# A change to a kernel

A Trainium2 kernel in raw Bass. Each change is traced through the code before it is run; then its result is given, and at the end why.

## The inputs

The reference program's inputs, by name, type and shape:

~~~text
x: float32 [4, 512, 128, 64]
L0_conv_ln_attn_g: float32 [8192]
L0_conv_ln_attn_b: float32 [8192]
L0_conv_ln_freq_g: float32 [8192]
L0_conv_ln_freq_b: float32 [8192]
L0_conv_ln_time_g: float32 [8192]
L0_conv_ln_time_b: float32 [8192]
L0_conv_Wk: float32 [8192, 64]
L0_conv_Wv: float32 [8192, 64]
L0_conv_Wr: float32 [8192, 64]
L0_conv_Wo: float32 [64, 8192]
L0_conv_w_decay: float32 [64]
L0_conv_freq_W: float32 [64, 64, 3]
L0_conv_freq_b: float32 [64]
L0_conv_time_W: float32 [8192, 1, 3]
L0_conv_time_b: float32 [8192]
L0_conv_time_ln_g: float32 [8192]
L0_conv_time_ln_b: float32 [8192]
L0_conv_ffn_W1: float32 [64, 256]
L0_conv_ffn_b1: float32 [256]
L0_conv_ffn_W2: float32 [256, 64]
L0_conv_ffn_b2: float32 [64]
L1_conv_ln_attn_g: float32 [8192]
L1_conv_ln_attn_b: float32 [8192]
L1_conv_ln_freq_g: float32 [8192]
L1_conv_ln_freq_b: float32 [8192]
L1_conv_ln_time_g: float32 [8192]
L1_conv_ln_time_b: float32 [8192]
L1_conv_Wk: float32 [8192, 64]
L1_conv_Wv: float32 [8192, 64]
L1_conv_Wr: float32 [8192, 64]
L1_conv_Wo: float32 [64, 8192]
L1_conv_w_decay: float32 [64]
L1_conv_freq_W: float32 [64, 64, 3]
L1_conv_freq_b: float32 [64]
L1_conv_time_W: float32 [8192, 1, 3]
L1_conv_time_b: float32 [8192]
L1_conv_time_ln_g: float32 [8192]
L1_conv_time_ln_b: float32 [8192]
L1_conv_ffn_W1: float32 [64, 256]
L1_conv_ffn_b1: float32 [256]
L1_conv_ffn_W2: float32 [256, 64]
L1_conv_ffn_b2: float32 [64]
~~~

## The kernel

This version passes the check below. Parts that the changes do not touch are left out, as marked.

~~~python
import concourse.bass as bass
from concourse import mybir
from contextlib import ExitStack
F32 = mybir.dt.float32
F32R = mybir.dt.float32r
ALU = mybir.AluOpType
ACT = mybir.ActivationFunctionType
P = 128
LAYERS = 2
BATCH, TIME, FREQ, HID = 4, 512, 128, 64
D = FREQ * HID
STATE = 64
CH = D // P
T = 128
TPB = TIME // T
TILES = BATCH * TPB
GC = 8
NG = CH // GC
HC = GC // 2
NH = CH // HC
NU = 2 * NH
PARTS = 3
QC = 16
NQ = CH // QC
ZS = NG + 1
EPS = 1e-5
LN_PER_TILE = 4
LN_PER_LAYER = 2 + TILES * LN_PER_TILE
PREP = 17
CHAIN_B = 25
CHAIN_BATCH = 1 + TPB * (51 + CHAIN_B)
CHAIN_LAYER = CHAIN_B + BATCH * CHAIN_BATCH
(G2, B2, G4, B4) = range(4)
(B1, G1, ONE, G3, B3, TB, W0, W1, W2) = range(9)
def build(nc, x_in, out, weights):
    x_mid = nc.dram_tensor("x_mid_dram", [TILES, P, CH, T], F32).ap()
    sources, targets = [x_in, x_mid], [x_mid, out]
    with ExitStack() as ctx:
        def sb(name, shape, dtype=F32):
            return ctx.enter_context(nc.sbuf_tensor(name, shape, dtype))
        def ps(name, shape):
            return ctx.enter_context(nc.psum_tensor(name, shape, F32))
        def sem(name):
            return ctx.enter_context(nc.semaphore(name))
        xt = sb("xt", [P, CH, T + 1])
        xa = [sb(f"xa{i}", [P, QC, T + 1]) for i in range(2)]
        to = sb("to", [P, CH + 2, T + 1])
        w_proj = sb("w_proj", [P, CH, 4 * STATE])
        w_out = sb("w_out", [P, CH // 2, P])
        z = sb("z", [P, 2, GC, T])
        mid = sb("mid", [P, 2, 2, HC * T])
        vec = sb("vec", [P, 4, CH])
        tap = sb("tap", [P, 4, CH])
        head0 = sb("head0", [P, CH, 2])
        head = sb("head", [P, CH, 2])
        w_up = sb("w_up", [P, 4 * HID])
        w_up_hi = sb("w_up_hi", [P, 4 * HID], F32R)
# ... lines 58 to 62 left out
        cols = sb("cols", [P, 8])
        ident = sb("ident", [P, P])
        ones = sb("ones", [P, P])
# ... lines 66 to 71 left out
        gram_wo = sb("gram_wo", [STATE, 2 * STATE])
        carry = sb("carry", [STATE, 1])
        sr = sb("sr", [P, 2 * T])
        kv = sb("kv", [P, T])
        states = sb("states", [STATE, T])
        wox = sb("wox", [P, T])
# ... lines 78 to 81 left out
        vecp = z[:, 0, 0:HC + 1, :].rearrange("p a (b c) -> p (a b) c", c=CH)
        pa = ps("pa", [P, 512])
        pg = ps("pg", [P, 512])
        pf = ps("pf", [P, 2, 2, 512])
        py = ps("py", [P, 2, 512])
        attn_ps, conv_ps = pf[:, 0], pf[:, 1]
        tap_ps = pf.rearrange("p s a (c t) -> p s (a c) t", t=T)
        xt_loaded = [sem(f"xt_loaded{q}") for q in range(NQ)]
        xa_loaded = [sem(f"xa_loaded{i}") for i in range(2)]
        stored = [sem(f"stored{q}") for q in range(NQ)]
        w_loaded = sem("w_loaded")
        ones_set = sem("ones_set")
        w_proj_loaded = [sem(f"w_proj_loaded{q}") for q in range(NQ)]
        consts_set = sem("consts_set")
        zeros_set = sem("zeros_set")
        prep_vec = sem("prep_vec")
        prep_act = sem("prep_act")
        prep_mm = sem("prep_mm")
        proj_done = sem("proj_done")
        var_ready = sem("var_ready")
        rstd_ready = sem("rstd_ready")
# ... lines 103 to 113 left out
        attn_done = sem("attn_done")
        x1_done = sem("x1_done")
# ... lines 116 to 121 left out
        to_done = sem("to_done")
        x3_done = sem("x3_done")
        high_done = sem("high_done")
        low_done = sem("low_done")
        up_done = sem("up_done")
        mid_done = sem("mid_done")
        down_done = sem("down_done")
        x4_done = sem("x4_done")
        block = ctx.enter_context(nc.Block())
        N_W_LOADS = 14
        def tile_loop(eng, body):
            with eng.Fori(0, BATCH) as b:
                for k in range(TPB):
                    body(k, b * TPB + k, b)
        @block.sync
        def _(sp):
            def piece(tensor, n, q):
                if isinstance(n, int):
                    return tensor[n, :, q * QC:(q + 1) * QC, :]
                n, ahead = n
                return tensor[ahead:TILES][bass.ds(n, 1), :, q * QC:(q + 1) * QC, :].rearrange("o p c t -> p (o c) t")
            def load_xa(source, n, q, run):
                if not (isinstance(run, int) and run * NQ + q < 2):
                    sp.wait_ge(proj_done, run * NQ + (q - 1))
                sp.dma_start(xa[q % 2][:, :, 0:T], piece(source, n, q)).then_inc(xa_loaded[q % 2], 16)
            def load_xt(source, n, q):
                sp.dma_start(xt[:, q * QC:(q + 1) * QC, 0:T], piece(source, n, q)).then_inc(xt_loaded[q], 16)
            def tile(source, target, layer, n, own, for_xt, after, after2=None):
                it, run = layer * TILES + n, layer * (TILES + 1) + n
                load_xa(source, after, 2, run + 1)
                load_xa(source, after, 3, run + 1)
                if after2 is not None:
                    load_xa(source, after2, 0, run + 2)
                    load_xa(source, after2, 1, run + 2)
                for q in range(NQ):
                    sp.wait_ge(x4_done, it * NH + (q + 1) * (QC // HC))
                    sp.dma_start(piece(target, own, q), xt[:, q * QC:(q + 1) * QC, 0:T]).then_inc(stored[q], 16)
                    if after2 is not None:
                        sp.wait_ge(stored[q], (it + 1) * 16)
                        load_xt(source, for_xt, q)
            for layer in range(LAYERS):
                w = weights[layer]
                if layer:
                    for q in range(NQ):
                        sp.wait_ge(stored[q], layer * TILES * 16)
                    sp.wait_ge(proj_done, layer * (TILES + 1) * NQ)
                    sp.wait_ge(diag_ready, layer * LN_PER_LAYER)
                n = 0
                for dst, src in [
                    (vec[:, :, :], w["vecs"][:, 0:4]), (vecp[:, 0:ONE], w["vecs"][:, 4:6]), (vecp[:, ONE + 1:W2 + 1], w["vecs"][:, 6:12]), (cols[:, :], w["cols"]),
                    (w_main[0:HID, 0:HID], w["freq_w"][1]), (w_main[HID:P, HID:P], w["freq_w"][1]),
                    (w_main[HID:P, 0:HID], w["freq_w"][2]), (w_main[0:HID, HID:P], w["freq_w"][0]),
                    (w_edge[HID:P, :], w["freq_w"][0]), (w_edge[0:HID, :], w["freq_w"][2]),
                    (w_up[0:HID, :], w["ffn_w1"]), (w_up[HID:P, :], w["ffn_w1"]),
                    (w_down[:, :, :], w["ffn_w2"].rearrange("(k p) n -> p k n", p=P)),
                    (w_out[:, :, :], w["w_out"]),
                ]:
                    sp.dma_start(dst, src).then_inc(w_loaded, 16)
                    n += 1
                assert n == N_W_LOADS
                for q in range(NQ):
                    sp.dma_start(w_proj[:, q * QC:(q + 1) * QC, :],
                                 w["w_proj"][:, q * QC:(q + 1) * QC, :]).then_inc(w_proj_loaded[q], 16)
                source, target, run = sources[layer], targets[layer], layer * (TILES + 1)
                for q in range(2):
                    load_xa(source, 0, q, run)
                for q in range(NQ):
                    load_xt(source, 0, q)
                for q in range(2, NQ):
                    load_xa(source, 0, q, run)
                for q in range(2):
                    load_xa(source, 1, q, run + 1)
                with sp.Fori(0, TILES - 2) as n:
                    tile(source, target, layer, n, (n, 0), (n, 1), (n + 1, 0), (n + 2, 0))
                tile(source, target, layer, TILES - 2, TILES - 2, TILES - 1, TILES - 1, 0)
                tile(source, target, layer, TILES - 1, TILES - 1, None, 0)
            for q in range(NQ):
                sp.wait_ge(stored[q], LAYERS * TILES * 16)
        @block.gpsimd
        def _(pool):
            nc.gpsimd.memset(ident[:, :], 0.0).then_inc(consts_set, 1)
            nc.gpsimd.memset(ones[:, :], 1.0).then_inc(consts_set, 1)
            nc.gpsimd.memset(stat[:, 15:16], -0.5).then_inc(consts_set, 1)
            nc.gpsimd.memset(to[:, 0, 0:T], 0.0).then_inc(consts_set, 1)
            nc.gpsimd.memset(to[:, CH + 1, 0:T], 0.0).then_inc(consts_set, 1)
            nc.gpsimd.memset(to[:, :, T:T + 1], 1.0).then_inc(consts_set, 1)
            nc.gpsimd.memset(xt[:, :, T:T + 1], 1.0).then_inc(consts_set, 1)
            nc.gpsimd.memset(xa[0][:, :, T:T + 1], 1.0).then_inc(consts_set, 1)
            nc.gpsimd.memset(xa[1][:, :, T:T + 1], 1.0).then_inc(consts_set, 1)
            pool.wait_ge(consts_set, 1)
            nc.gpsimd.affine_select(out=ident[:, :], in_=ident[:, :], compare_op=ALU.not_equal, fill=1.0,
                                    base=0, pattern=[[-1, P]], channel_multiplier=1).then_inc(consts_set, 1)
            with pool.Fori(0, LAYERS) as layer:
                def rstd(number):
                    pool.wait_ge(var_ready, number)
                    nc.gpsimd.tensor_tensor(stat[:, 6:7], stat[:, 5:6], stat[:, 15:16], ALU.pow).then_inc(rstd_ready, 1)
                for ln in range(2):
                    rstd(layer * LN_PER_LAYER + (ln + 1))
                with pool.Fori(0, TILES) as n:
                    for ln in range(LN_PER_TILE):
                        rstd(layer * LN_PER_LAYER + n * LN_PER_TILE + (2 + ln + 1))
        N_CONSTS = 10
        @block.scalar
        def _(act):
            def halves(s):
                return [(0, HC, 1), (HC, GC, 2)] if s == 0 else [(0, GC, s + 2)]
            def affine(dst, it, phase, s, scale, bias, also=None, part=None):
                for i0, i1, count in halves(s) if part is None else [(*part, s + 2)]:
                    act.wait_ge(z_ready, (it * 3 + phase) * ZS + count)
                    for i in range(i0, i1):
                        c = GC * s + i
                        last = nc.scalar.activation(dst(i), z[:, s % 2, i, :], ACT.Identity,
                                                    bias=bias[:, c:c + 1], scale=scale[:, c:c + 1])
                        if also is not None:
                            last = also(i)
                    if part is None or i1 == GC:
                        last.then_inc(z_used, 1)
            with act.Fori(0, LAYERS) as layer:
                act.wait_ge(w_loaded, (layer + 1) * (N_W_LOADS * 16))
                nc.scalar.activation(cols[0:STATE, 5:6], cols[0:STATE, 4:5], ACT.Exp).then_inc(prep_act, 1)
                act.wait_ge(prep_act, layer * 2 + 1)
                nc.scalar.activation(cols[0:STATE, 6:7], cols[0:STATE, 5:6], ACT.Exp, scale=-1.0).then_inc(prep_act, 1)
                def gate(ib):
                    act.wait_ge(gate_in, ib + 1)
                    nc.scalar.activation(rr, rr, ACT.Tanh, scale=0.5).then_inc(gate_done, 1)
                gate(layer * (TILES + 1))
                def tile(k, n, b):
                    it = layer * TILES + n
                    for s in range(NG + 2):
                        if s < NG:
                            affine(lambda i: to[:, 1 + GC * s + i, 0:T], it, 0, s, vec[:, G2], vec[:, B2])
                        for j in (2 * s - 3, 2 * s - 2):
                            if 0 <= j < NH:
                                act.wait_ge(conv_done, it * NH + (j + 1))
                                if j >= 2:
                                    act.wait_ge(x2_done, it * NH + (j - 1))
                                nc.scalar.activation(fo[:, j % 2, :], conv_ps[:, j % 2, :], ACT.Gelu_apprx_tanh,
                                                     bias=cols[:, 0:1]).then_inc(fo_done, 1)
                    for s in range(NG):
                        if s >= 2:
                            act.wait_ge(to_done, it * NG + (s - 1))
                        affine(lambda i: to[:, 1 + GC * s + i, 0:T], it, 1, s, tap[:, 2], tap[:, 3],
                               lambda i: nc.scalar.activation(tap_ps[:, s % 2, i, 1:T], z[:, s % 2, i, 0:T - 1],
                                                              ACT.Identity, scale=tap[:, 1, GC * s + i:GC * s + i + 1]))
                        nc.scalar.activation(ulast[:, GC * s:GC * (s + 1), :], z[:, s % 2, :, T - 2:T],
                                             ACT.Identity).then_inc(u_saved, 1)
                    def high(j):
                        act.wait_ge(x3_done, it * ZS + (1 if j == 0 else j // 2 + 2))
                        if j >= PARTS:
                            act.wait_ge(up_done, it * NU + 2 * (j - PARTS + 1))
                        for par in range(2):
                            own = slice(HID * par, HID * (par + 1))
                            nc.scalar.activation(x3_parts[j % PARTS][par][own, :].rearrange("p (c t) -> p c t", t=T),
                                                 xt[own, HC * j:HC * (j + 1), 0:T], ACT.Identity).then_inc(high_done, 1)
                    for s in range(NG + 2):
                        if s < 2:
                            affine(lambda i: z[:, s % 2, i, :], it, 2, s, vec[:, G4], vec[:, B4])
                        if s == 0:
                            high(0)
                            high(1)
                        if s >= 2:
                            for u in range(4 * (s - 2), 4 * (s - 1)):
                                act.wait_ge(up_done, it * NU + (u + 1))
                                if u >= 2:
                                    act.wait_ge(down_done, it * NU + (u - 1))
                                nc.scalar.activation(mid[:, u % 2], pf[:, u % 2], ACT.Gelu_apprx_tanh,
                                                     bias=cols[:, 1 + u % 2:2 + u % 2]).then_inc(mid_done, 1)
                                if u % 2 == 0 and s < NG:
                                    affine(lambda i: z[:, s % 2, i, :], it, 2, s, vec[:, G4], vec[:, B4],
                                           part=(u // 2 % 2 * HC, (u // 2 % 2 + 1) * HC))
                                if u % 2 == 1 and u // 2 + 2 < NH:
                                    high(u // 2 + 2)
                        if s == 4:
                            gate(layer * (TILES + 1) + n + 1)
                tile_loop(act, tile)
        @block.vector
        def _(dve):
            v = nc.vector
            B_STEPS = (1, 5, 7, 8, 10, 12, 14)
            v.memset(sr[:, :], 0.0).then_inc(zeros_set, 1)
            dve.wait_ge(zeros_set, 1)
            dve.wait_ge(consts_set, N_CONSTS)
            with dve.Fori(0, LAYERS) as layer:
                step = [0]
                def prep(ins):
                    step[0] += 1
                    ins.then_inc(prep_vec, 1)
                    if step[0] < PREP:
                        dve.wait_ge(prep_vec, layer * PREP + step[0])
                v.memset(vecp[:, ONE], 1.0).then_inc(ones_set, 1)
                dve.wait_ge(prep_act, layer * 2 + 2)
                dve.wait_ge(prep_mm, layer * 2 + 1)
                prep(v.tensor_tensor(w_proj[:, :, 0:3 * STATE], w_proj[:, :, 0:3 * STATE],
                                     vecp[:, G1].unsqueeze(2).to_broadcast([P, CH, 3 * STATE]), ALU.mult))
                sums = pg[:, 0:8].rearrange("p (m i) -> p i m", i=4)
                prep(v.tensor_copy(proj_const[:, 0:2], sums[:, 0]))
                prep(v.tensor_scalar(proj_const[:, 2:4], sums[:, 1], -1.0, None, ALU.mult))
                prep(v.tensor_copy(wo_sum[STATE:P, :], pg[STATE:P, 4 + 2:4 + 3]))
                dve.wait_ge(prep_mm, layer * 2 + 2)
                for m in range(2):
                    prep(v.tensor_copy(gram_wo[:, m * STATE:(m + 1) * STATE], pf[0:STATE, 0, 0, 0:STATE]))
                prep(v.tensor_copy(w_up_hi[:, :], w_up[:, :]))
                prep(v.tensor_tensor(w_up_lo[:, :], w_up[:, :], w_up_hi[:, :].bitcast(F32), ALU.subtract))
                for k in range(3):
                    prep(v.tensor_tensor(tap[:, k], vecp[:, G3], vecp[:, W0 + k], ALU.mult))
                prep(v.tensor_tensor(tap[:, 3], vecp[:, W0], vecp[:, W1], ALU.add))
                prep(v.scalar_tensor_tensor(out=head0[:, :, 0], in0=tap[:, 3], scalar=-1.0, in1=vecp[:, B3],
                                            op0=ALU.mult, op1=ALU.mult))
                prep(v.scalar_tensor_tensor(out=head0[:, :, 1], in0=vecp[:, W0], scalar=-1.0, in1=vecp[:, B3],
                                            op0=ALU.mult, op1=ALU.mult))
                prep(v.tensor_tensor(tap[:, 3], tap[:, 3], vecp[:, W2], ALU.add))
                prep(v.tensor_tensor(tap[:, 3], tap[:, 3], vecp[:, B3], ALU.mult))
                prep(v.tensor_tensor(tap[:, 3], tap[:, 3], vecp[:, TB], ALU.add))
                assert step[0] == PREP
                MEAN, SQ, NVAR, VAR, RSTD = 0, 1, 4, 5, 6
                def chain_from(start, n_chain):
                    def link(ins, wait=True):
                        n_chain[0] += 1
                        ins.then_inc(chain, 1)
                        if wait:
                            dve.wait_ge(chain, start + n_chain[0])
                        return n_chain[0]
                    return link
                def gram_stats(link, bank, at):
                    link(v.scalar_tensor_tensor(out=bank[:, at:at + T], in0=bank[:, at:at + T], scalar=1.0 / D,
                                                in1=ident[:, :], op0=ALU.mult, op1=ALU.mult,
                                                accum_out=stat[:, SQ:SQ + 1]))
                    link(v.tensor_scalar(stat[:, MEAN:MEAN + 1], bank[:, at + T:at + T + 1], 1.0 / D, None, ALU.mult))
                def stats_to_diag(link, ln):
                    link(v.scalar_tensor_tensor(out=stat[:, NVAR:NVAR + 1], in0=stat[:, MEAN:MEAN + 1],
                                                scalar=stat[:, MEAN:MEAN + 1], in1=stat[:, SQ:SQ + 1],
                                                op0=ALU.mult, op1=ALU.subtract))
                    link(v.tensor_scalar(stat[:, NVAR:NVAR + 1], stat[:, NVAR:NVAR + 1], -1.0, 0.0, ALU.mult, ALU.max))
                    v.tensor_scalar(stat[:, VAR:VAR + 1], stat[:, NVAR:NVAR + 1], EPS, None,
                                    ALU.add).then_inc(var_ready, 1)
                    link(v.tensor_scalar(diag[:, T:2 * T], ident[:, :], stat[:, MEAN:MEAN + 1], None, ALU.mult))
                    dve.wait_ge(rstd_ready, ln + 1)
                    v.tensor_scalar(diag[:, 0:T], ident[:, :], stat[:, RSTD:RSTD + 1], None,
                                    ALU.mult).then_inc(diag_ready, 1)
                def take_rows(link, ln, dst, wait=True):
                    dve.wait_ge(rows_done, ln + 1)
                    link(v.tensor_copy(dst, pg[:, 2 * T:4 * T]), wait)
                def b_segments(link, ib, ln, first):
                    def stats_of_x():
                        dve.wait_ge(proj_done, (ib + 1) * NQ)
                        gram_stats(link, pa, 2 * T)
                        stats_to_diag(link, ln)
                    def gate_input():
                        take_rows(link, ln, rows_b[:, 0:2 * T])
                        mean_rstd = rows_b[:, 2 * T:3 * T]
                        link(v.tensor_tensor(mean_rstd, rows_b[:, 0:T], rows_b[:, T:2 * T], ALU.mult))
                        link(v.tensor_tensor(rr, pa[0:STATE, T:2 * T], rows_b[0:STATE, 0:T], ALU.mult))
                        link(v.scalar_tensor_tensor(out=rr, in0=mean_rstd[0:STATE, :],
                                                    scalar=proj_const[0:STATE, 3:4], in1=rr,
                                                    op0=ALU.mult, op1=ALU.add))
                        v.tensor_scalar(rr, rr, proj_const[0:STATE, 1:2], None, ALU.add).then_inc(gate_in, 1)
                    def scan():
                        mean_rstd = rows_b[:, 2 * T:3 * T]
                        link(v.tensor_tensor(kv[:, :], pa[:, 0:T], rows_b[:, 0:T], ALU.mult))
                        link(v.scalar_tensor_tensor(out=kv[:, :], in0=mean_rstd, scalar=proj_const[:, 2:3],
                                                    in1=kv[:, :], op0=ALU.mult, op1=ALU.add))
                        link(v.tensor_scalar(kv[:, :], kv[:, :], proj_const[:, 0:1], None, ALU.add))
                        link(v.tensor_copy(vlow, kv[STATE:P, :]))
                        link(v.tensor_tensor(vlow, kv[0:STATE, :], vlow, ALU.mult))
                        if first:
                            link(v.memset(carry[:, :], 0.0))
                        else:
                            link(v.tensor_copy(carry[:, :], states[:, T - 1:T]))
                        link(v.tensor_tensor_scan(states[:, :], cols[0:STATE, 6:7].to_broadcast([STATE, T]),
                                                  vlow, carry[:, 0:1], ALU.mult, ALU.add))
                        link(v.tensor_scalar(wox[STATE:P, :], pa[STATE:P, T:2 * T], 2.0, None, ALU.mult))
                    def gated_state():
                        dve.wait_ge(gate_done, ib + 1)
                        link(v.tensor_scalar(rr, rr, 0.5, 0.5, ALU.mult, ALU.add))
                        v.tensor_tensor(sr[0:STATE, 0:T], rr, states[:, :], ALU.mult).then_inc(sr_ready, 1)
                        v.tensor_tensor(sr[STATE:P, T:2 * T], rr, states[:, :], ALU.mult).then_inc(sr_ready, 1)
                    def quadratic():
                        dve.wait_ge(gsr_done, ib + 1)
                        link(v.tensor_tensor(wox[STATE:P, :], pg[STATE:P, 0:T], wox[STATE:P, :], ALU.add))
                        v.tensor_tensor(wox[STATE:P, :], wox[STATE:P, :], sr[STATE:P, T:2 * T],
                                        ALU.mult).then_inc(quad_ready, 1)
                    def stats_of_x1():
                        dve.wait_ge(sums_done, ib + 1)
                        for at in range(2):
                            link(v.scalar_tensor_tensor(out=stat[:, at:at + 1], in0=pg[:, T + at:T + at + 1],
                                                        scalar=1.0 / D, in1=stat[:, at:at + 1],
                                                        op0=ALU.mult, op1=ALU.add))
                        stats_to_diag(link, ln + 1)
                    def rows_of_x1():
                        take_rows(link, ln + 1, rows_b[:, 0:2 * T], False)
                    return [stats_of_x, gate_input, scan, gated_state, quadratic, stats_of_x1, rows_of_x1]
                dve.wait_ge(prep_vec, (layer + 1) * PREP)
                steps = [0]
                for segment in b_segments(chain_from(layer * CHAIN_LAYER, steps), layer * (TILES + 1),
# ... lines 416 to 419 left out
                def tile(k, n, b):
# ... lines 421 to 430 left out
                    def zs(phase, s):
                        return (it * 3 + phase) * ZS + (s + 2)
                    def centre(src, c, s, i0, i1, r):
                        mean = r[:, T:2 * T].unsqueeze(1).to_broadcast([P, i1 - i0, T])
                        return link(v.tensor_tensor(z[:, s % 2, i0:i1], src[:, c:c + i1 - i0, 0:T], mean,
                                                    ALU.subtract), wait=False)
                    def scale(centred, s, i0, i1, r):
                        rstd = r[:, 0:T].unsqueeze(1).to_broadcast([P, i1 - i0, T])
                        dve.wait_ge(chain, start + centred)
                        v.tensor_tensor(z[:, s % 2, i0:i1], z[:, s % 2, i0:i1], rstd, ALU.mult).then_inc(z_ready, 1)
                    def normalise(src, c, s, r):
                        for i0, i1 in ((0, HC), (HC, GC)) if s == 0 else ((0, GC),):
                            scale(centre(src, c + i0, s, i0, i1, r), s, i0, i1, r)
                    for s in range(NG + 3):
                        if s < NG:
                            xg = x[:, GC * s:GC * (s + 1), 0:T]
                            if GC * s % QC == 0:
                                dve.wait_ge(xt_loaded[GC * s // QC], (it + 1) * 16)
                            dve.wait_ge(attn_done, it * NG + (s + 1))
                            v.tensor_tensor(xg, xg, attn_ps.rearrange("p a (c t) -> p (a c) t", t=T),
                                            ALU.add).then_inc(x1_done, 1)
                            dve.wait_ge(x1_done, it * NG + (s + 1))
                            if s >= 2:
                                dve.wait_ge(z_used, zs(0, s - 2))
                            normalise(x, GC * s, s, rows_b)
                        for j in (2 * (s - 1) - 3, 2 * (s - 1) - 2):
                            if 0 <= j < NH:
                                dve.wait_ge(fo_done, it * NH + (j + 1))
# ... lines 459 to 465 left out
                    for s in range(NG + 1):
                        g = s - 1
                        if s < NG:
                            dve.wait_ge(z_used, zs(1, s - 2) if s >= 2 else zs(0, NG - 2 + s))
                            if s >= 2:
                                dve.wait_ge(to_done, it * NG + (s - 1))
                                dve.wait_ge(u_saved, it * NG + (s - 1))
                            normalise(x, GC * s, s, rows)
                        if g >= 0:
# ... lines 475 to 477 left out
                            link(v.tensor_tensor(tg[:, :, 1:T], tg[:, :, 1:T], tap_ps[:, g % 2, :, 1:T], ALU.add))
                            v.tensor_tensor(tg[:, :, 0:2], tg[:, :, 0:2], head[:, cs, :], ALU.add).then_inc(head_used, 1)
                            for i in range(GC):
                                c = GC * g + i
                                last = v.scalar_tensor_tensor(
                                    out=tg[:, i, 2:T], in0=z[:, g % 2, i, 0:T - 2], scalar=tap[:, 0, c:c + 1],
                                    in1=tg[:, i, 2:T], op0=ALU.mult, op1=ALU.add)
                            last.then_inc(to_done, 1)
                    dve.wait_ge(u_saved, it * NG + NG)
                    dve.wait_ge(head_used, it * NG + NG)
                    link(v.tensor_tensor(head[:, :, 0], ulast[:, :, 0], tap[:, 0], ALU.mult))
                    link(v.tensor_tensor(head[:, :, 1], ulast[:, :, 1], tap[:, 1], ALU.mult))
# ... lines 490 to 496 left out
                    def ffn_residual(j):
                        dve.wait_ge(down_done, it * NU + (2 * j + 2))
                        xh = x[:, HC * j:HC * (j + 1), 0:T]
                        v.scalar_tensor_tensor(out=xh, in0=py[:, j % 2].rearrange("p (c t) -> p c t", t=T),
                                               scalar=cols[:, 3:4], in1=xh, op0=ALU.add, op1=ALU.add).then_inc(x4_done, 1)
                    def add_time_conv(s, half=0):
                        i0, i1 = (half * HC, (half + 1) * HC) if s == 0 else (0, GC)
                        dve.wait_ge(z_used, (it * 3 + 2) * ZS + (half + 1 if s == 0 else s + 2))
                        xg = x[:, GC * s + i0:GC * s + i1, 0:T]
                        v.tensor_tensor(xg, xg, z[:, s % 2, i0:i1], ALU.add).then_inc(x3_done, 1)
                    def low(j):
                        for par in range(2):
                            own, other = (slice(HID * p, HID * (p + 1)) for p in (par, 1 - par))
                            part = x3_parts[j % PARTS][par]
                            dve.wait_ge(high_done, it * (2 * NH) + (2 * j + par + 1))
                            v.tensor_tensor(part[other, :].rearrange("p (c t) -> p c t", t=T),
                                            x[own, HC * j:HC * (j + 1), 0:T],
                                            part[own, :].bitcast(F32).rearrange("p (c t) -> p c t", t=T),
                                            ALU.subtract).then_inc(low_done, 1)
# ... lines 516 to 520 left out
                    for t in range(NH + 3):
# ... lines 522 to 531 left out
                        if t >= 3:
                            ffn_residual(t - 3)
                        if t in B_STEPS:
                            b_next[B_STEPS.index(t)]()
                    assert k < TPB - 1 or batch_steps[0] == CHAIN_BATCH, batch_steps[0]
                tile_loop(dve, tile)
        @block.tensor
        def _(pe):
            mm = nc.tensor.matmul
            A_FIRST = 7
            A_HELD = (44, 47)
            B_GROUPS = (0, 3, 4, 5)
            def gram(bank, at, x, c, first, last, **more):
                return mm(bank[:, at:at + T + 1], x[:, c, 0:T], x[:, c, :], start=first, stop=last, **more)
            def project(run, chunks):
                for c in chunks:
                    q, i = c // QC, c % QC
                    x = xa[q % 2]
                    if i == 0:
                        pe.wait_ge(xa_loaded[q % 2], (run * (NQ // 2) + (q // 2 + 1)) * 16)
                    stop = c == CH - 1
                    mm(pa[:, 0:T], w_proj[:, c, 0:P], x[:, i, 0:T], start=c == 0, stop=stop, skip_group_check=True)
                    mm(pa[:, T:2 * T], w_proj[:, c, P:2 * P], x[:, i, 0:T], start=False, stop=stop, skip_group_check=True)
                    last = gram(pa, 2 * T, x, i, False, stop, skip_group_check=True)
                    if i == QC - 1:
                        last.then_inc(proj_done, 1)
            def broadcast_rows(ln):
                pe.wait_ge(diag_ready, ln + 1)
                mm(pg[:, 2 * T:4 * T], ones[:, :], diag[:, :], start=True, stop=True).then_inc(rows_done, 1)
            def b_segments(ib, ln):
                def gram_times_state():
                    pe.wait_ge(sr_ready, ib * 2 + 2)
                    mm(pg[:, 0:T], gram_wo[:, :], sr[0:STATE, 0:T], start=True, stop=True).then_inc(gsr_done, 1)
                def sums():
                    pe.wait_ge(quad_ready, ib + 1)
                    mm(pg[:, T:T + 1], sr[STATE:P, T:2 * T], wo_sum[STATE:P, :], start=True, stop=True)
                    mm(pg[:, T + 1:T + 2], wox[STATE:P, :], ones[STATE:P, 0:1], start=True,
                       stop=True).then_inc(sums_done, 1)
                return [lambda: broadcast_rows(ln), gram_times_state, sums, lambda: broadcast_rows(ln + 1)]
            pe.wait_ge(consts_set, N_CONSTS)
            pe.wait_ge(zeros_set, 1)
            with pe.Fori(0, LAYERS) as layer:
                pe.wait_ge(w_loaded, (layer + 1) * (N_W_LOADS * 16))
                pe.wait_ge(ones_set, layer + 1)
                for c in range(CH):
                    if c % QC == 0:
                        pe.wait_ge(w_proj_loaded[c // QC], (layer + 1) * 16)
                    for m in range(2):
                        last = mm(pg[:, m * 4:m * 4 + 3], w_proj[:, c, m * P:(m + 1) * P], vecp[:, B1:ONE + 1, c],
                                  start=c == 0 and m == 0, stop=c == CH - 1, skip_group_check=True)
                last.then_inc(prep_mm, 1)
                for c in range(CH):
                    last = mm(pf[0:STATE, 0, 0, 0:STATE], w_proj[:, c, 3 * STATE:], w_proj[:, c, 3 * STATE:],
                              start=c == 0, stop=c == CH - 1)
                last.then_inc(prep_mm, 1)
                pe.wait_ge(prep_vec, (layer + 1) * PREP)
                project(layer * (TILES + 1), range(CH))
                for segment in b_segments(layer * (TILES + 1), layer * LN_PER_LAYER):
                    segment()
                def tile(k, n, b):
                    it = layer * TILES + n
                    x = xt
                    ln = layer * LN_PER_LAYER + n * LN_PER_TILE + 2
                    run = layer * (TILES + 1) + n + 1
                    for s in range(NG + 4):
                        if s < NG:
                            if s >= 1:
                                pe.wait_ge(x1_done, it * NG + s)
                            for i in range(GC // 2):
                                last = mm(attn_ps[:, i // 2, (i % 2) * 2 * T:(i % 2 + 1) * 2 * T],
                                          w_out[:, GC * s // 2 + i, :], sr[:, :], start=True, stop=True)
                            last.then_inc(attn_done, 1)
                        for j in (2 * s - 3, 2 * s - 2):
                            if 0 <= j < NH:
                                pe.wait_ge(z_used, it * (3 * ZS) + min(HC * (j + 1) // GC + 2, ZS))
                                if j >= 2:
                                    pe.wait_ge(fo_done, it * NH + (j - 1))
                                c = 1 + HC * j
                                mm(conv_ps[:, j % 2, :], w_main[:, :], to[:, c:c + HC, 0:T], start=True, stop=False)
                                mm(conv_ps[0:HID, j % 2, :], w_edge[HID:P, :], to[HID:P, c - 1:c + HC - 1, 0:T],
                                   start=False, stop=True)
                                mm(conv_ps[HID:P, j % 2, :], w_edge[0:HID, :], to[0:HID, c + 1:c + HC + 1, 0:T],
                                   start=False, stop=True).then_inc(conv_done, 1)
                        for j in (2 * (s - 2) - 3, 2 * (s - 2) - 2):
                            if 0 <= j < NH:
                                pe.wait_ge(x2_done, it * NH + (j + 1))
                                for c in range(HC * j, HC * (j + 1)):
                                    last = gram(pg, 0, x, c, c == 0, c == CH - 1)
                    last.then_inc(gram_done, 1)
                    project(run, range(0, A_FIRST))
                    broadcast_rows(ln)
                    project(run, range(A_FIRST, A_HELD[0]))
                    for g in range(NG):
                        pe.wait_ge(to_done, it * NG + (g + 1))
                        if g == 0:
                            pe.wait_ge(z_ready, it * (3 * ZS) + (ZS + 1))
                        for c in range(GC * g, GC * (g + 1)):
                            last = gram(pg, 0, to, 1 + c, c == 0, c == CH - 1)
                    last.then_inc(gram_done, 1)
                    project(run, range(*A_HELD))
                    broadcast_rows(ln + 1)
                    project(run, range(A_HELD[1], CH))
                    b_next = b_segments(run, ln + 2)
                    def up(u):
                        j, k = u // 2, u % 2
                        if k == 0:
                            pe.wait_ge(low_done, it * (2 * NH) + (2 * j + 2))
                        if u >= 2:
                            pe.wait_ge(mid_done, it * NU + (u - 1))
                        for par in range(2):
                            for i, w in enumerate((w_up_lo, w_up_hi)):
                                last = mm(pf[:, u % 2, par, :], w[:, k * P:(k + 1) * P], x3_parts[j % PARTS][par][:, :],
                                          start=i == 0, stop=i == 1)
                        last.then_inc(up_done, 1)
                    up(0)
                    for u in range(NU):
                        if u + 1 < NU:
                            up(u + 1)
                        j, k = u // 2, u % 2
                        pe.wait_ge(mid_done, it * NU + (u + 1))
                        if k == 0 and j >= 2:
                            pe.wait_ge(x4_done, it * NH + (j - 1))
                        for par in range(2):
                            last = mm(py[HID * par:HID * (par + 1), j % 2, :], w_down[:, k, :], mid[:, u % 2, par, :],
                                      start=k == 0, stop=k == 1)
                        last.then_inc(down_done, 1)
                        if u % 4 == 3 and u // 4 in B_GROUPS:
                            b_next[B_GROUPS.index(u // 4)]()
                tile_loop(pe, tile)
VECTORS = ["ln_freq_g", "ln_freq_b", "time_ln_g", "time_ln_b",
           "ln_attn_b", "ln_attn_g", "ln_time_g", "ln_time_b", "time_b"]
def kernel(**inputs):
# ... lines 664 to 668 left out
    def dram(name, a):
        a = np.ascontiguousarray(a)
        arrays[name] = a
        return nc.dram_tensor(name, a.shape, F32, kind="ExternalInput").ap()
    x = np.asarray(inputs["x"]).reshape(BATCH, TPB, T, CH, P)
    x_in = dram("x_dram", x.transpose(0, 1, 4, 3, 2).reshape(TILES, P, CH, T))
    weights = []
    for layer in range(LAYERS):
        w = {k[len("L0_conv_"):]: np.asarray(a) for k, a in inputs.items() if k.startswith(f"L{layer}_conv_")}
        vecs = np.stack([w[k] for k in VECTORS] + [w["time_W"][:, 0, k] for k in range(3)])
        proj = np.concatenate([w["Wk"], w["Wv"], w["Wr"], w["Wo"].T], axis=1)
        zero = np.zeros(P, vecs.dtype)
        cols = np.stack([np.tile(w["freq_b"], 2), w["ffn_b1"][:P], w["ffn_b1"][P:], np.tile(w["ffn_b2"], 2),
                         np.tile(w["w_decay"], 2), zero, zero, zero], axis=1)
        weights.append({
            "vecs": dram(f"vecs{layer}_dram", vecs.reshape(len(vecs), CH, P).transpose(2, 0, 1)),
            "w_proj": dram(f"w_proj{layer}_dram", proj.reshape(CH, P, 4 * STATE).transpose(1, 0, 2)),
            "w_out": dram(f"w_out{layer}_dram",
                          w["Wo"].reshape(STATE, CH // 2, 2, P).transpose(2, 0, 1, 3).reshape(P, CH // 2, P)),
            "freq_w": dram(f"freq_w{layer}_dram", w["freq_W"].transpose(2, 1, 0)),
            "ffn_w1": dram(f"ffn_w1{layer}_dram", w["ffn_W1"]),
            "ffn_w2": dram(f"ffn_w2{layer}_dram", w["ffn_W2"]),
            "cols": dram(f"cols{layer}_dram", cols),
        })
    out = nc.dram_tensor("out_dram", [TILES, P, CH, T], F32, kind="ExternalOutput").ap()
    build(nc, x_in, out, weights)
    r = run_bass_kernel_spmd(nc, [arrays], core_ids=[0])
    y = r.results[0]["out_dram"].reshape(BATCH, TPB, P, CH, T)
    return np.ascontiguousarray(y.transpose(0, 1, 4, 3, 2).reshape(BATCH, TIME, FREQ, HID))
~~~

## The check

Each version is built for the chip and then run in the instruction-level simulator with its race detector on. The run must end, and the outputs must be finite and agree with the reference within bounds. A version can fail by a data race, a semaphore race, a deadlock, NaN or inf, wrong values, a read of memory that it has not written, or a refusal by the build. The simulator fills memory that was never written with NaN and refuses most reads of bytes that still belong to an earlier tile.

## Change 1, to the kernel above

~~~diff
--- before.py
+++ after.py
@@ -26,12 +26,12 @@
 EPS = 1e-5
 LN_PER_TILE = 4
 LN_PER_LAYER = 2 + TILES * LN_PER_TILE
-PREP = 17
+PREP = 19 + NQ - 1
 CHAIN_B = 25
 CHAIN_BATCH = 1 + TPB * (51 + CHAIN_B)
 CHAIN_LAYER = CHAIN_B + BATCH * CHAIN_BATCH
 (G2, B2, G4, B4) = range(4)
-(B1, G1, ONE, G3, B3, TB, W0, W1, W2) = range(9)
+(B1, G1, G3, B3, TB, W0, W1, W2) = range(8)
 def build(nc, x_in, out, weights):
     x_mid = nc.dram_tensor("x_mid_dram", [TILES, P, CH, T], F32).ap()
     sources, targets = [x_in, x_mid], [x_mid, out]
@@ -45,7 +45,7 @@
         xt = sb("xt", [P, CH, T + 1])
         xa = [sb(f"xa{i}", [P, QC, T + 1]) for i in range(2)]
         to = sb("to", [P, CH + 2, T + 1])
-        w_proj = sb("w_proj", [P, CH, 4 * STATE])
+        w_proj = sb("w_proj", [P, CH, 4 * STATE + 3])
         w_out = sb("w_out", [P, CH // 2, P])
         z = sb("z", [P, 2, GC, T])
         mid = sb("mid", [P, 2, 2, HC * T])
@@ -90,7 +90,6 @@
         xa_loaded = [sem(f"xa_loaded{i}") for i in range(2)]
         stored = [sem(f"stored{q}") for q in range(NQ)]
         w_loaded = sem("w_loaded")
-        ones_set = sem("ones_set")
         w_proj_loaded = [sem(f"w_proj_loaded{q}") for q in range(NQ)]
         consts_set = sem("consts_set")
         zeros_set = sem("zeros_set")
@@ -128,7 +127,7 @@
         down_done = sem("down_done")
         x4_done = sem("x4_done")
         block = ctx.enter_context(nc.Block())
-        N_W_LOADS = 14
+        N_W_LOADS = 13
         def tile_loop(eng, body):
             with eng.Fori(0, BATCH) as b:
                 for k in range(TPB):
@@ -146,6 +145,13 @@
                 sp.dma_start(xa[q % 2][:, :, 0:T], piece(source, n, q)).then_inc(xa_loaded[q % 2], 16)
             def load_xt(source, n, q):
                 sp.dma_start(xt[:, q * QC:(q + 1) * QC, 0:T], piece(source, n, q)).then_inc(xt_loaded[q], 16)
+            def load_w_out(layer):
+                sp.dma_start(w_out[:, :, :], weights[layer]["w_out"]).then_inc(w_loaded, 16)
+            def load_projections(layer):
+                w = weights[layer]
+                for q in range(NQ):
+                    sp.dma_start(w_proj[:, q * QC:(q + 1) * QC, :],
+                                 w["w_proj"][:, q * QC:(q + 1) * QC, :]).then_inc(w_proj_loaded[q], 16)
             def tile(source, target, layer, n, own, for_xt, after, after2=None):
                 it, run = layer * TILES + n, layer * (TILES + 1) + n
                 load_xa(source, after, 2, run + 1)
@@ -153,9 +159,14 @@
                 if after2 is not None:
                     load_xa(source, after2, 0, run + 2)
                     load_xa(source, after2, 1, run + 2)
+                elif layer + 1 < LAYERS:
+                    sp.wait_ge(proj_done, (layer + 1) * (TILES + 1) * NQ)
+                    load_projections(layer + 1)
                 for q in range(NQ):
                     sp.wait_ge(x4_done, it * NH + (q + 1) * (QC // HC))
                     sp.dma_start(piece(target, own, q), xt[:, q * QC:(q + 1) * QC, 0:T]).then_inc(stored[q], 16)
+                    if q == 0 and after2 is None and layer + 1 < LAYERS:
+                        load_w_out(layer + 1)
                     if after2 is not None:
                         sp.wait_ge(stored[q], (it + 1) * 16)
                         load_xt(source, for_xt, q)
@@ -164,31 +175,30 @@
                 if layer:
                     for q in range(NQ):
                         sp.wait_ge(stored[q], layer * TILES * 16)
-                    sp.wait_ge(proj_done, layer * (TILES + 1) * NQ)
                     sp.wait_ge(diag_ready, layer * LN_PER_LAYER)
                 n = 0
                 for dst, src in [
-                    (vec[:, :, :], w["vecs"][:, 0:4]), (vecp[:, 0:ONE], w["vecs"][:, 4:6]), (vecp[:, ONE + 1:W2 + 1], w["vecs"][:, 6:12]), (cols[:, :], w["cols"]),
+                    (vec[:, :, :], w["vecs"][:, 0:4]), (vecp[:, 0:W2 + 1], w["vecs"][:, 4:12]), (cols[:, :], w["cols"]),
                     (w_main[0:HID, 0:HID], w["freq_w"][1]), (w_main[HID:P, HID:P], w["freq_w"][1]),
                     (w_main[HID:P, 0:HID], w["freq_w"][2]), (w_main[0:HID, HID:P], w["freq_w"][0]),
                     (w_edge[HID:P, :], w["freq_w"][0]), (w_edge[0:HID, :], w["freq_w"][2]),
                     (w_up[0:HID, :], w["ffn_w1"]), (w_up[HID:P, :], w["ffn_w1"]),
                     (w_down[:, :, :], w["ffn_w2"].rearrange("(k p) n -> p k n", p=P)),
-                    (w_out[:, :, :], w["w_out"]),
                 ]:
                     sp.dma_start(dst, src).then_inc(w_loaded, 16)
                     n += 1
-                assert n == N_W_LOADS
-                for q in range(NQ):
-                    sp.dma_start(w_proj[:, q * QC:(q + 1) * QC, :],
-                                 w["w_proj"][:, q * QC:(q + 1) * QC, :]).then_inc(w_proj_loaded[q], 16)
+                assert n == N_W_LOADS - 1
+                if layer == 0:
+                    load_projections(0)
                 source, target, run = sources[layer], targets[layer], layer * (TILES + 1)
                 for q in range(2):
                     load_xa(source, 0, q, run)
+                if layer == 0:
+                    load_w_out(0)
+                for q in range(2, NQ):
+                    load_xa(source, 0, q, run)
                 for q in range(NQ):
                     load_xt(source, 0, q)
-                for q in range(2, NQ):
-                    load_xa(source, 0, q, run)
                 for q in range(2):
                     load_xa(source, 1, q, run + 1)
                 with sp.Fori(0, TILES - 2) as n:
@@ -308,18 +318,21 @@
                     ins.then_inc(prep_vec, 1)
                     if step[0] < PREP:
                         dve.wait_ge(prep_vec, layer * PREP + step[0])
-                v.memset(vecp[:, ONE], 1.0).then_inc(ones_set, 1)
                 dve.wait_ge(prep_act, layer * 2 + 2)
                 dve.wait_ge(prep_mm, layer * 2 + 1)
-                prep(v.tensor_tensor(w_proj[:, :, 0:3 * STATE], w_proj[:, :, 0:3 * STATE],
-                                     vecp[:, G1].unsqueeze(2).to_broadcast([P, CH, 3 * STATE]), ALU.mult))
+                for m, dst in enumerate((kv, wox)):
+                    prep(v.tensor_copy(dst[STATE:STATE + 3, :], pf[STATE:STATE + 3, 0, 0, m * P:(m + 1) * P]))
+                for q in range(NQ):
+                    cs = slice(q * QC, (q + 1) * QC)
+                    prep(v.tensor_tensor(w_proj[:, cs, 0:3 * STATE], w_proj[:, cs, 0:3 * STATE],
+                                         vecp[:, G1, cs].unsqueeze(2).to_broadcast([P, QC, 3 * STATE]), ALU.mult))
+                dve.wait_ge(prep_mm, layer * 2 + 2)
                 sums = pg[:, 0:8].rearrange("p (m i) -> p i m", i=4)
                 prep(v.tensor_copy(proj_const[:, 0:2], sums[:, 0]))
                 prep(v.tensor_scalar(proj_const[:, 2:4], sums[:, 1], -1.0, None, ALU.mult))
                 prep(v.tensor_copy(wo_sum[STATE:P, :], pg[STATE:P, 4 + 2:4 + 3]))
-                dve.wait_ge(prep_mm, layer * 2 + 2)
                 for m in range(2):
-                    prep(v.tensor_copy(gram_wo[:, m * STATE:(m + 1) * STATE], pf[0:STATE, 0, 0, 0:STATE]))
+                    prep(v.tensor_copy(gram_wo[:, m * STATE:(m + 1) * STATE], pf[0:STATE, 0, 0, 3 * STATE:4 * STATE]))
                 prep(v.tensor_copy(w_up_hi[:, :], w_up[:, :]))
                 prep(v.tensor_tensor(w_up_lo[:, :], w_up[:, :], w_up_hi[:, :].bitcast(F32), ALU.subtract))
                 for k in range(3):
@@ -446,7 +459,7 @@
                             xg = x[:, GC * s:GC * (s + 1), 0:T]
                             if GC * s % QC == 0:
                                 dve.wait_ge(xt_loaded[GC * s // QC], (it + 1) * 16)
-                            dve.wait_ge(attn_done, it * NG + (s + 1))
+                            dve.wait_ge(attn_done, layer * (TILES * NG + 1) + n * NG + (s + 1))
                             v.tensor_tensor(xg, xg, attn_ps.rearrange("p a (c t) -> p (a c) t", t=T),
                                             ALU.add).then_inc(x1_done, 1)
                             dve.wait_ge(x1_done, it * NG + (s + 1))
@@ -538,8 +551,8 @@
         @block.tensor
         def _(pe):
             mm = nc.tensor.matmul
-            A_FIRST = 7
-            A_HELD = (44, 47)
+            A_FIRST = 4
+            A_HELD = (44, 46)
             B_GROUPS = (0, 3, 4, 5)
             def gram(bank, at, x, c, first, last, **more):
                 return mm(bank[:, at:at + T + 1], x[:, c, 0:T], x[:, c, :], start=first, stop=last, **more)
@@ -571,36 +584,39 @@
             pe.wait_ge(consts_set, N_CONSTS)
             pe.wait_ge(zeros_set, 1)
             with pe.Fori(0, LAYERS) as layer:
-                pe.wait_ge(w_loaded, (layer + 1) * (N_W_LOADS * 16))
-                pe.wait_ge(ones_set, layer + 1)
                 for c in range(CH):
                     if c % QC == 0:
                         pe.wait_ge(w_proj_loaded[c // QC], (layer + 1) * 16)
-                    for m in range(2):
-                        last = mm(pg[:, m * 4:m * 4 + 3], w_proj[:, c, m * P:(m + 1) * P], vecp[:, B1:ONE + 1, c],
-                                  start=c == 0 and m == 0, stop=c == CH - 1, skip_group_check=True)
-                last.then_inc(prep_mm, 1)
-                for c in range(CH):
-                    last = mm(pf[0:STATE, 0, 0, 0:STATE], w_proj[:, c, 3 * STATE:], w_proj[:, c, 3 * STATE:],
+                    last = mm(pf[0:STATE + 3, 0, 0, 0:4 * STATE], w_proj[:, c, 3 * STATE:], w_proj[:, c, 0:4 * STATE],
                               start=c == 0, stop=c == CH - 1)
                 last.then_inc(prep_mm, 1)
+                pe.wait_ge(prep_vec, layer * PREP + 2)
+                for m in range(2):
+                    last = mm(pg[:, m * 4:m * 4 + 3], wox[STATE:STATE + 3, 0:P] if m else kv[STATE:STATE + 3, :],
+                              ident[STATE:STATE + 3, STATE:STATE + 3], start=True, stop=True)
+                last.then_inc(prep_mm, 1)
+                for q in range(NQ):
+                    pe.wait_ge(prep_vec, layer * PREP + 2 + q + 1)
+                    project(layer * (TILES + 1), range(q * QC, (q + 1) * QC))
                 pe.wait_ge(prep_vec, (layer + 1) * PREP)
-                project(layer * (TILES + 1), range(CH))
+                pe.wait_ge(w_loaded, (layer + 1) * (N_W_LOADS * 16))
                 for segment in b_segments(layer * (TILES + 1), layer * LN_PER_LAYER):
                     segment()
+                def attn(s):
+                    for i in range(GC // 2):
+                        last = mm(attn_ps[:, i // 2, (i % 2) * 2 * T:(i % 2 + 1) * 2 * T],
+                                  w_out[:, GC * s // 2 + i, :], sr[:, :], start=True, stop=True)
+                    last.then_inc(attn_done, 1)
+                attn(0)
                 def tile(k, n, b):
                     it = layer * TILES + n
                     x = xt
                     ln = layer * LN_PER_LAYER + n * LN_PER_TILE + 2
                     run = layer * (TILES + 1) + n + 1
                     for s in range(NG + 4):
-                        if s < NG:
-                            if s >= 1:
-                                pe.wait_ge(x1_done, it * NG + s)
-                            for i in range(GC // 2):
-                                last = mm(attn_ps[:, i // 2, (i % 2) * 2 * T:(i % 2 + 1) * 2 * T],
-                                          w_out[:, GC * s // 2 + i, :], sr[:, :], start=True, stop=True)
-                            last.then_inc(attn_done, 1)
+                        if 1 <= s < NG:
+                            pe.wait_ge(x1_done, it * NG + s)
+                            attn(s)
                         for j in (2 * s - 3, 2 * s - 2):
                             if 0 <= j < NH:
                                 pe.wait_ge(z_used, it * (3 * ZS) + min(HC * (j + 1) // GC + 2, ZS))
@@ -648,6 +664,9 @@
                         if u + 1 < NU:
                             up(u + 1)
                         j, k = u // 2, u % 2
+                        if u == NU - 1:
+                            pe.wait_ge(mid_done, it * NU + u)
+                            attn(0)
                         pe.wait_ge(mid_done, it * NU + (u + 1))
                         if k == 0 and j >= 2:
                             pe.wait_ge(x4_done, it * NH + (j - 1))
@@ -676,13 +695,14 @@
     for layer in range(LAYERS):
         w = {k[len("L0_conv_"):]: np.asarray(a) for k, a in inputs.items() if k.startswith(f"L{layer}_conv_")}
         vecs = np.stack([w[k] for k in VECTORS] + [w["time_W"][:, 0, k] for k in range(3)])
-        proj = np.concatenate([w["Wk"], w["Wv"], w["Wr"], w["Wo"].T], axis=1)
+        proj = np.concatenate([w["Wk"], w["Wv"], w["Wr"], w["Wo"].T, w["ln_attn_b"][:, None], w["ln_attn_g"][:, None],
+                               np.ones((D, 1), vecs.dtype)], axis=1)
         zero = np.zeros(P, vecs.dtype)
         cols = np.stack([np.tile(w["freq_b"], 2), w["ffn_b1"][:P], w["ffn_b1"][P:], np.tile(w["ffn_b2"], 2),
                          np.tile(w["w_decay"], 2), zero, zero, zero], axis=1)
         weights.append({
             "vecs": dram(f"vecs{layer}_dram", vecs.reshape(len(vecs), CH, P).transpose(2, 0, 1)),
-            "w_proj": dram(f"w_proj{layer}_dram", proj.reshape(CH, P, 4 * STATE).transpose(1, 0, 2)),
+            "w_proj": dram(f"w_proj{layer}_dram", proj.reshape(CH, P, 4 * STATE + 3).transpose(1, 0, 2)),
             "w_out": dram(f"w_out{layer}_dram",
                           w["Wo"].reshape(STATE, CH // 2, 2, P).transpose(2, 0, 1, 3).reshape(P, CH // 2, P)),
             "freq_w": dram(f"freq_w{layer}_dram", w["freq_W"].transpose(2, 1, 0)),
~~~

### Trace

1. The hunks, in order.
- Constants: PREP becomes 22; ONE disappears, so 8 rows of vecp are used.
- `w_proj` gains 3 columns (768 bytes per partition). `ones_set` goes. N_W_LOADS is 13.
- SP: new `load_w_out` and `load_projections`. Both are called for the next layer inside the last tile. vecp comes in one load. The initial loads are reordered, and a `proj_done` wait leaves the layer head.
- DVE prep: the ones memset goes. There are two copies from pf into kv/wox rows 64-66, w_proj is scaled in four pieces, and gram_wo is taken from pf columns 192-255.
- DVE `attn_done` wait: new count.
- PE: A_FIRST and A_HELD change. One merged prep matmul runs into pf[0:67], two small matmuls go into pg, and the first project runs by quarters.
- PE: `attn(s)` is factored out, with `attn(0)` in each layer prologue and at u == NU-1 of each tile.
- Host: three columns are appended to proj.

2. Counts. CH = 64, GC = 8, NG = 8, HC = 4, NH = 16, NU = 32, NQ = 4, TILES = 16. The prep calls are 2 copies, 4 scales, 3 copies of sums, 2 gram_wo, 2 for w_up, 3 taps, then 1, 2 and 3 more: 22. PREP = 19+4-1 = 22, so they agree. The load list has vec, vecp, cols, four w_main, two w_edge, two w_up and w_down: 12. With w_out that is 13, and `assert n == N_W_LOADS - 1` holds.

3. Prep matmul operands. `w_proj[:, c, 3 * STATE:]` is 67 columns stationary and `w_proj[:, c, 0:4 * STATE]` is 256 moving. The output pf[0:67,0,0,0:256] is 1 KiB, inside one bank. Rows 64-66 hold the sums with ln_attn_b, ln_attn_g and one, which matches the old B1, G1, ONE. Columns 192-255 of rows 0-63 hold the gram of Wo.T, which matches the new gram_wo source. The copies go from partitions 64-66 to 64-66. The second matmul has K = 3 starting at partition 64 for both operands, and `ident[64:67, 64:67]` is a 3x3 identity. It gives pg[:, m*4:m*4+3] transposed from kv or wox. At m = 1, `start=True` clears the bank's written bits but not its data, as the Trainium skill's PSUM page states, so columns 0-2 survive.

4. Prep handshakes. Does PE read kv/wox before they are written? `pe.wait_ge(prep_vec, layer * PREP + 2)` closes it. Does DVE scale w_proj while PE reads it unscaled? `dve.wait_ge(prep_mm, layer * 2 + 1)` follows the last gram matmul, and matmuls complete in program order. Quarter q of project waits for prep_vec 3+q, which is the q-th scale. pg is read after prep_mm +2. The G1 row is covered because DVE waits for prep_act, which ACT raises only after w_loaded.

5. Deadlock at the start. SP issues the list, w_proj, xa 0 and 1 and w_out before `load_xa(source, 0, 2, run)`, which waits for proj_done 1. That needs PE quarter 0, then prep_vec 3, then w_loaded 208. All 13 loads are already issued, so the chain moves. xt loads follow, and the first tile waits for them only later. This closes.

6. attn_done counts. Per layer there is 1 in the prologue, 7 per tile for s = 1..7, and 1 at the end of each tile: 1 + 16*8 = 129. DVE in layer 0, n = 0, s = 0 waits for 1. At n = 1, s = 0 it waits for 9 = 1+7+1. In layer 1, n = 0 it waits for 129+1 = 130, the prologue's increment in layer 1. So the increment of the last tile of layer 0 (number 129) is surplus: its attn result is computed but thrown away.

7. PSUM for `attn(0)` at u = 31. It writes pf[:,0]. The last earlier reader is ACT's mid for u = 30, and `pe.wait_ge(mid_done, it * NU + u)` asks for 31 counts, so u = 30 is finished. up(31) wrote pf[:,1]. sr was written by gated_state, and PE waited for sr_ready in `gram_times_state`, run at u = 15 (group 3). The slot and sr are ordered.

8. Early load of w_proj. Does the load for layer 1 overwrite columns that project still reads? `sp.wait_ge(proj_done, (layer + 1) * (TILES + 1) * NQ)` is 68, the last gram of the last project in tile 15. The increment follows all w_proj matmuls on PE, so this closes.

9. Early load of w_out. In the last tile (after2 None, layer 0, it = 15) SP does `sp.wait_ge(x4_done, it * NH + (q + 1) * (QC // HC))` for q = 0, that is 244. It then issues the store and `load_w_out(layer + 1)`. The fourth x4_done of this tile comes from ffn_residual(3), which waits for down_done of u = 7. The reads by attn(1..7) of this tile lie before that through attn_done, x1_done and the later stages. Does any other read of w_out remain?

10. It does. On PE, `if u == NU - 1:` has no exception for the last tile, so at it = 15, u = 31 `attn(0)` runs. It reads `w_out[:, GC * s // 2 + i, :]` for i = 0..3, chunks 0-3. The SP write covers `w_out[:, :, :]`, the same bytes. The write may be issued once x4_done is 244, far ahead of u = 31.

11. Does anything order the two? For the read first, SP would have to wait for something after u = 31, but its wait is met by residual 3. PE at u = 30 even demands `x4_done, it * NH + (j - 1)` with j = 15, that is 254, so 244 is passed well before the surplus read. For the write first, PE would have to wait on w_loaded. Its only such wait is `pe.wait_ge(w_loaded, (layer + 1) * (N_W_LOADS * 16))`, met in layer 0 at 208 and next in layer 1 at 416, after this read. The waits between, on mid_done, low_done, x4_done, sr_ready, quad_ready and diag_ready, come from ACT and DVE. Of these ACT waits on w_loaded only at a layer head, and neither engine's printed lines carry this DMA's completion. The Trainium skill's DMA page says that only the full completion count shows that the data has landed, so issue alone gives no order. The read of chunks 0-3 and the DMA write of those chunks are unordered.

12. Is the discarded result an excuse? Its value is never used: layer 1 recomputes attn(0) after w_loaded reaches 416. The outputs may therefore stay right, but a race detector judges the accesses, not their use.

13. Remaining places. For kv and wox in layer 1, earlier readers are on DVE or passed through sums_done. pg is rewritten after prep_vec +2, which DVE raises after its last reads of the preceding tile. A_FIRST 4 and A_HELD (44, 46) only move the points of broadcast_rows: the project ranges 0-4, 4-44, 44-46, 46-64 cover every chunk once, and proj_done still fires at chunks 15, 31, 47 and 63. The lines left out of the DVE tile do not touch w_out on PE or SP.

14. Weighing. Counts, shapes and handshakes close. The fault is the surplus `attn(0)` of layer 0's last tile reading w_out while `load_w_out(1)` is allowed to overwrite it, with no semaphore in between on any schedule. The forecast is a data race on w_out in SBUF at the end of layer 0.

Verdict before the run: it fails with a data race (chance of passing: 6 in 100).

### Result

The version failed with a data race.

~~~text
RaceCondition: Single-core race (core 0)
READ(w_out) without proper synchronization with prior op WRITE(w_out) that updates w_loaded to 224, but this READ only waited on w_loaded >= 208. The prior op is SDMA packets on HWDGE queue of SP (qSPDynamicHW) engines 0,1,2,3,4,5,6,7,8,9,10,11,12,13,14,15 (#214 on engine 0).
Prior Instruction I-225 :  SP DMACopy out=[dt.float32@w_out_set:[[4096, 128], [1, 4096]]] in=[dt.float32@w_out1_dram_set:[[4096, 128], [1, 4096]]] queue=qSPDynamicHW mode=Copy oob_is_err=True cce_op=AluOpType.bypass single_packet=False ant_dge_precooked=True  update:S[w_loaded]+=16
Current Instruction I-11265 :  PE Matmult wait:S[mid_done]>=R[PE_tmp_11258] out=[dt.float32@pf_set:[[2048, 128], [1, 256]]] in=[dt.float32@sr_set:[[256, 128], [1, 256]], dt.float32@w_out_set:[[4096, 128], [1, 128]]] start_tensor_calc=True stop_tensor_calc=True tile_size=(128, 128) tile_position=(0, 0) 
~~~

## Trying a fix

Steps 9 to 11 found this fault. The `w_loaded` value 224 is the early `load_w_out(1)`, one DMA past layer 0's 208; the PE Matmult is the surplus `attn(0)`. The load must follow that read, as `x4_done` 256 does through `down_done` of u = 31.

~~~diff
--- before.py
+++ after.py
@@ -166,5 +166,5 @@
                     sp.wait_ge(x4_done, it * NH + (q + 1) * (QC // HC))
                     sp.dma_start(piece(target, own, q), xt[:, q * QC:(q + 1) * QC, 0:T]).then_inc(stored[q], 16)
-                    if q == 0 and after2 is None and layer + 1 < LAYERS:
+                    if q == NQ - 1 and after2 is None and layer + 1 < LAYERS:
                         load_w_out(layer + 1)
                     if after2 is not None:
~~~

At q = 3 SP has waited for `x4_done` 256, raised by `ffn_residual(15)` after `down_done` of u = 31, which PE issues behind `attn(0)`. The load is thus ordered after every layer 0 read of `w_out`. It remains one load of 16, so 416 still holds, and nothing before it waits for it. No space is added. The remaining risk is a second fault in layer 1 that the first stop hid; the recounted handshakes make it small. Chance of passing: 90 in 100.

The patched version passed the check.

The pass confirms that `x4_done` 256 orders the surplus read before the load, with the counts unchanged; the patched version was not run on a chip. The patch cures the race. It gives up part of the early load: the `w_out` DMA is now issued after the last residual of layer 0 and behind the issue of its fourth store, but stays ahead of the layer head. The printed code shows no second place to mend. The forecast's doubt about a hidden fault in layer 1 did not come true.

## Why change 1 failed

The message reports a read of `w_out` that did not wait for the increment of the write before it. Such a pair is in order if the read waits for the write's full increment, or if the write is issued after a wait that covers the read, directly or through other engines. Before the change both held with ease. `w_out` was loaded in the list at the layer head, for layer 1 after all stores of layer 0, and PE waited for the full `w_loaded` count before it entered a tile. No tile ended in an `attn(0)`.

On a chip the outputs should survive (not run): the surplus result is never used, and layer 1 recomputes `attn(0)`.

The trace in hindsight. The trace's forecast was right. Steps 10 and 11 decided it: `attn(0)` has no exception for the last tile, and SP's gate of 244 is met long before u = 31. The recounts hold: 22 preps, 12 loads plus `w_out`, 129 increments per layer, 68 for `proj_done`, and 254 at u = 30. The message confirms the pair, with the write met first and the read second, and the 208 of step 11. The patched version's pass bears out, for the simulator, what steps 3 to 8 say of the prep matmuls, the counts and the early `w_proj` load. Step 13's remark on the left-out DVE lines holds by their place alone: they stand in the vector block, not in PE's or SP's. What they touch on DVE is not printed.

To carry over. When a weight load is moved ahead of the layer boundary and a matmul is also hoisted to the end of every tile, check the last tile: a surplus read whose result is discarded still needs an order against the load that overwrites its operand.
